# A change to a kernel

A Trainium2 kernel in raw Bass. Each change is traced through the code before it is run; then its result is given, and at the end why.

## The inputs

The reference program's inputs, by name, type and shape:

~~~text
x: float32 [8, 256, 512]
ctx_2048: float32 [8, 256, 512]
mask_BxS2_ff1: float32 [8, 256]
L0_xattn_Wq: float32 [512, 512]
L0_xattn_bq: float32 [512]
L0_xattn_Wk: float32 [512, 512]
L0_xattn_bk: float32 [512]
L0_xattn_Wv: float32 [512, 512]
L0_xattn_bv: float32 [512]
L0_xattn_Wqf: float32 [64, 32]
L0_xattn_Wkf: float32 [64, 32]
L0_xattn_Wo: float32 [512, 512]
L0_xattn_bo: float32 [512]
L0_ffn_w_gate: float32 [2048, 512]
L0_ffn_w_up: float32 [2048, 512]
L0_ffn_w_down: float32 [512, 2048]
L0_ffn_subln_weight: float32 [2048]
~~~

## The kernel

This version passes the check below. Parts that the changes do not touch are left out, as marked.

~~~python
from contextlib import ExitStack
import concourse.bass as bass
from concourse import mybir
F32 = mybir.dt.float32
F16 = mybir.dt.float16
BF16 = mybir.dt.bfloat16
I16 = mybir.dt.int16
I16 = mybir.dt.int16
I8 = mybir.dt.int8
ALU = mybir.AluOpType
ACT = mybir.ActivationFunctionType
AX_X = mybir.AxisListType.X
RADD = bass.bass_isa.ReduceOp.add
P = 128
B, S, H = 8, 256, 512
NH, HD, FD, FF = 16, 32, 64, 2048
T = B * S
NT = T // P
GT = 4
G = NT // GT
GN = GT * P
BPG = GN // S
TPB = S // P
KC = H // P
PAIRS = NH // 2
FK = FF // P
NC = 3 * KC
ROUND = 1.5 * 2.0 ** 23
CW = FF // 2
NCH = NC * FF // CW
CPM = NCH // 3
KVW = 2 * HD + 2
XT = 3
STATS2_AT = range(3, 9)
LARGEST2_AT, SCALE2_AT, QUANTISE2_AT, CUBES2_AT = 9, 10, (10, 11), 11
NB = FF // 512
PAIRED = 3
EARLY = 12
LAG = 3
HALVED = NT - 2
QUAD = P // HD
W_SCALE = 16.0
F_SCALE = 4.0
KV_DOWN = 2.0 ** -8
DEN_SCALE = W_SCALE * F_SCALE * 4.0
LN_EPS, SUB_EPS, CLIP_EPS, DEN_EPS = 1e-5, 1e-6, 1e-5, 1e-8
def units(text):
    return [(u[0], int(u[1:])) for u in text.split()]
TURNS = [
    units(
        "F0 F1 F2 F3 F4 F5 F6 F7 Q0 Q1 S0 S1 S2 S3 "
        "R0 R1 R2 R3 Q2 Q3 K0 V0 R4 R5 R6 R7 K1 K2 "
        "N0 N1 K3 N2 N3 N4 N5 V1 V2 W0 N6 N7 V3 "),
# ... lines 54 to 69 left out
LAST_BANKS = {"O1": 4, "R0": 0, "R1": 1, "R2": 2, "R3": 3, "O2": 5, "R4": 0, "R5": 1, "R6": 6, "R7": 7,
              "O3": 4, "N0": 0, "N1": 1, "N2": 6, "N3": 7, "N4": 6, "N5": 7, "N6": 6, "N7": 7,
              "P0": 6, "P1": 7, "P2": 6, "P3": 7}
ACT_AFTER = [
# ... lines 74 to 141 left out
DVE_AFTER = [
# ... lines 143 to 181 left out
DVE_LATER = {14: (("quant2", 1),), 18: (("cubes2",),)}
STAGES = {
# ... lines 184 to 194 left out
PER = {s: sum(1 for u in TURNS[1] if u[0] == s) for s in STAGES}
OWN = [s for s in STAGES if s != "G"]
def turn(o):
    found = []
    for s, i in TURNS[o]:
        stage, g = {"O": ("O", o - 1), "P": ("O", o), "G": ("G", 0), "K": ("K", o + 1), "V": ("V", o + 1)}.get(s, (s, o))
        found.append((stage, g, i))
    return found
def gate_bank(u):
    return 2 * ((u + 1) % PAIRED)
def lay_out():
    bank, before, held = {}, {}, {}
# ... lines 207 to 211 left out
        for at, u in zip(TURNS[o], turn(o)):
# ... lines 213 to 224 left out
BANK, BEFORE = lay_out()
class Chain:
    def __init__(self, eng, sem):
        self.eng, self.sem, self.base, self.turn, self.per, self.n = eng, sem, 0, None, 0, 0
    def start(self, turn=None, per=0, turns=1):
        self.turn, self.per, self.n, self.turns = turn, per, 0, turns
    def end(self):
        assert self.turn is None or self.n == self.per, (self.n, self.per)
        self.base += self.n * self.turns
    def __call__(self, instruction):
        self.n += 1
        instruction.then_inc(self.sem, 1)
        at = self.base + self.n
        if self.turn is not None:
            at = self.turn * self.per + at
        self.eng.wait_ge(self.sem, at)
def layer_kernel(nc, x, ctxT, maskT, wqT, wkT, wvT, woT, wqfT, wkfT, bqT, bkT, bv, bo, wffn, sublnw, out):
    with ExitStack() as top:
        def keep(name, shape, dt=F32):
            return top.enter_context(nc.sbuf_tensor(name, shape, dt))
        ps = top.enter_context(nc.psum_tensor("ps", [P, 8, 512], F32))
# ... lines 246 to 254 left out
        xqb_ok = top.enter_context(nc.semaphore("xqb_ok"))
        xqT_in = [top.enter_context(nc.semaphore(f"xqT_in_{k}")) for k in range(XT)]
        ln2 = SecondLN(keep, lambda name: top.enter_context(nc.semaphore(name)), xs, xq, xmax)
        layer(nc, ps, xs, tern, area, ln2, wmean, x, ctxT, maskT, wqT, wkT, wvT, woT, wqfT, wkfT,
              bqT, bkT, bv, bo, wffn, xq, xqb, xqT, xqb_ok, xqT_in, xmax, sublnw, out)
def layer(nc, ps, xs, tern, area, ln2, wmean, x, ctxT, maskT, wqT, wkT, wvT, woT, wqfT, wkfT,
          bqT, bkT, bv, bo, wffn, xq, xqb, xqT, xqb_ok, xqT_in, xmax, sublnw, out):
    with ExitStack() as ctx:
        def sb(name, shape, dt=F32):
            return ctx.enter_context(nc.sbuf_tensor(name, shape, dt))
        def sem(name):
            return ctx.enter_context(nc.semaphore(name))
# ... lines 267 to 280 left out
        fl = sb("fl", [P, 8 * GN], F16)
# ... lines 282 to 316 left out
        RAW = NC * FF // 2 // CW
# ... lines 318 to 361 left out
        def split_x(n):
            return o2[:, n % 2, :] if n in (2, 3) else xn2[:, n % 2, :]
        def normed(n):
            return o32[:, n - 1, :] if n in (1, 2) else xn[:, :]
        def landed(n):
            return 16 * (n // 2 + 1)
        def raw_place(m, j):
            if m == 0:
                return j, 1
            if m == 1:
                return (CPM + j // 2, 1) if j % 2 else (CPM // 2 + j // 2, 2)
            return CPM + j % 4, 2 if j >= CPM // 2 else 3
        SUM_ORDER = ((0, 1, 2, 3, 4, 5, 6, 7), (1, 3, 5, 7, 0, 2, 4, 6), (4, 5, 6, 7, 0, 1, 2, 3))
        def chunk_source(c):
            m, j = divmod(c, CPM)
            if m == 2 and j >= CPM // 2:
                return again[j - CPM // 2]
            return raw[:, raw_place(m, j)[0]]
        R2 = 4
        HALF = FF // 2
        w32 = w16[:, :, :, :].rearrange("p k c n -> p (k c n)").bitcast(F32)
        subln = w32[:, 0:FF]
# ... lines 384 to 386 left out
        acts = (w32[:, FF:2 * FF], fh[:, :].bitcast(F32))
        actg = (v16[:, :, :, :, :].rearrange("p k t a n -> p (k t a n)").bitcast(F32)[:, 0:FF], fl[:, :].bitcast(F32))
        aq = [b.rearrange("p k n -> p (k n)").bitcast(BF16) for b in (xn2[:, :, :], o2[:, :, :])]
        aqT = [b.bitcast(BF16).rearrange("p c (k n) -> p (c k) n", n=P) for b in (
            ctxh[:, :, :], ctxl[:, :, :], xT[:, 0:KC, :])]
# ... lines 392 to 397 left out
        qs, dq = sb("qs", [P, NT]), sb("dq", [P, NT])
        amax = sb("amax", [P, NT, 2])
        mx, inv = sb("mx", [P, 1]), sb("inv", [P, 1])
        var, nt, frstd = sb("var", [P, 2]), sb("nt", [P, 2]), sb("rstdf", [P, 2])
        eps = sb("eps", [P, 1])
        subln_in = sem("subln_in")
        G_filled, U_filled, relu_ok, relu2_ok = sem("G_filled"), sem("U_filled"), sem("relu_ok"), sem("relu2_ok")
        acts_ok, actg_ok, ssq_ok = sem("acts_ok"), sem("actg_ok"), sem("ssq_ok")
        cube_ok, sd_ok, qs_ok = sem("cube_ok"), sem("sd_ok"), sem("qs_ok")
        scaled_ok, aq_ok = sem("scaled_ok"), sem("aq_ok")
        D_filled, res_ok = sem("D_filled"), sem("res_ok")
        aqT_in = [sem(f"aqT_in_{k}") for k in range(LAG)]
        last_aq_ok = sem("last_aq_ok")
        last_aqT_in = [[sem(f"last_aqT_in_{s}_{h}") for h in range(2)] for s in range(2)]
        out_done = [sem(f"out_done_{k}") for k in range(2)]
        ffn_chain = sem("ffn_chain")
        gate_w = [tern[:, c, :] for c in range(KC)]
        up_w = [tern[:, KC + c, :] for c in range(KC)]
        down_w = tern[:, 2 * KC:3 * KC, :].rearrange("p c (k n) -> p (c k) n", n=H)
        out_dram = out.rearrange("(t p) h -> t p h", p=P)
        def gate_acc(u):
            return ps[:, gate_bank(u), :]
        def up_acc(u):
            return ps[:, gate_bank(u) + 1, :]
        def down_bank(s):
            return ps[:, 6 + s % 2, :]
        def landed_in(s, ring):
            return 16 * (s // ring + 1)
        block = ctx.enter_context(nc.Block())
        @block.sync
        def _(sp):
# ... lines 429 to 448 left out
            def raw_chunk(m, j):
                slot = raw_place(m, j)[0]
                sp.dma_start(raw[:, slot], wffn[m * CPM + j]).then_inc(raw_in[slot], 16)
            def raw_up_odd(k):
                sp.wait_ge(w_low, 2)
                raw_chunk(1, 2 * k + 1)
            def raw_up_even(k):
                sp.wait_ge(rounded, CPM // 2 + k + 1)
                raw_chunk(1, 2 * k)
            def raw_down_late(k):
                sp.wait_ge(rounded, CPM + 2 * k + 2)
                raw_chunk(2, CPM // 2 + k)
            def raw_down_early(k):
                sp.wait_ge(weighed, 2 * CPM + k + 1)
                raw_chunk(2, k)
            def raw_down_again(k):
                if k < 2:
                    sp.wait_ge(filled["V"], G * GT)
                else:
                    sp.wait_ge(filled["Q"], G * KC)
                sp.dma_start(again[k], wffn[2 * CPM + CPM // 2 + k]).then_inc(again_in[k], 16)
            def load_x(o):
                if o < G:
                    sp.dma_start(xs[:, o * GT:(o + 1) * GT, :], x_dram[o]).then_inc(x_in[o], 16)
            def load_context(o):
                if o < G:
                    sp.wait_ge(ctx_split, o * KC)
                    sp.dma_start(ctxf, ctx_dram[o]).then_inc(ctx_in[o], 16)
            def turn_x(o, t):
                if o == G:
                    return
                n = o * GT + t
                if o > 0:
                    sp.wait_ge(filled["Q"], o * KC)
                sp.wait_ge(feat_ok, 1)
                sp.wait_ge(xn_split, n + 1)
                sp.dma_start_transpose(xT[:, :, t * P:t * P + P], split_x(n)).then_inc(xT_in[n % 2], 16)
            def turn_o(o, t):
                n = o * GT + t
                sp.wait_ge(wk_low, KC)
                if o > 0:
                    sp.wait_ge(filled["O"], (o - 1) * GT + t + 1)
                sp.wait_ge(o_split, n + 1)
                sp.dma_start_transpose(oT[:, :, t * P:t * P + P], o2[:, n % 2, :]).then_inc(oT_in[n % 2], 16)
# ... lines 493 to 548 left out
            raw_down_again(0)
            sp.dma_start(subln, sublnw.rearrange("(a n) -> a n", a=1).broadcast_to((P, FF))).then_inc(subln_in, 16)
            raw_down_again(1)
            raw_down_again(2)
# ... lines 553 to 557 left out
            def store(t):
                sp.wait_ge(res_ok, t + 1)
                sp.dma_start(out_dram[t], res[:, t % 2, :]).then_inc(out_done[t % 2], 16)
            for s in range(NT + LAG + 1):
                if s > LAG and s != NT:
                    store(s - LAG - 1)
                j = s + 2
                if j < NT:
                    sp.wait_ge(xqb_ok, j + 1)
                    if j >= XT:
                        sp.wait_ge(U_filled, NB * (j - XT + 1))
                    sp.dma_start_transpose(xqT[:, j % XT], xqb[:, j % 2, :]).then_inc(xqT_in[j % XT], 16)
                if s > HALVED and s <= NT:
                    t = s - 1
                    sp.wait_ge(D_filled, t - LAG + 1)
                    for h in ((0, 1) if t < NT - 1 else (1, 0)):
                        if t < NT - 1:
                            sp.wait_ge(aq_ok, HALVED + h + 1)
                        else:
                            sp.wait_ge(last_aq_ok, 2 - h)
                        sp.dma_start_transpose(aqT[t % LAG][:, FK // 2 * h:FK // 2 * h + FK // 2],
                                               aq[t % 2][:, HALF * h:HALF * h + HALF])\
                            .then_inc(last_aqT_in[t - HALVED][h], 16)
                    if s == NT:
                        store(s - LAG - 1)
                elif 1 <= s <= HALVED:
                    sp.wait_ge(aq_ok, s)
                    if s > LAG:
                        sp.wait_ge(D_filled, s - LAG)
                    sp.dma_start_transpose(aqT[(s - 1) % LAG], aq[(s - 1) % 2])\
                        .then_inc(aqT_in[(s - 1) % LAG], 16)
            for k in range(2):
                sp.wait_ge(out_done[k], 16 * NT // 2)
        @block.gpsimd
        def _(pool):
            nc.gpsimd.memset(featf, 0.0).then_inc(feat_zero, 1)
            nc.gpsimd.memset(magic[:, 0:1], ROUND).then_inc(magic_ok, 1)
            nc.gpsimd.memset(magic[:, 1:2], -ROUND).then_inc(magic_ok, 1)
            nc.gpsimd.memset(zero[:, :], 0.0).then_inc(magic_ok, 1)
            nc.gpsimd.memset(ones[:, :], 1.0).then_inc(magic_ok, 1)
            nc.gpsimd.memset(eps[:, :], SUB_EPS).then_inc(magic_ok, 1)
            nc.gpsimd.memset(kvf[:, :, :, :], 0.0).then_inc(kv_zero, 1)
            def mask_columns(o):
                if o == G:
                    return
                if o > 0:
                    pool.wait_ge(filled["S"], o * 2 * BPG)
                for m, v in ((maskh, vh), (maskl, vl)):
                    nc.gpsimd.tensor_copy(v[:, :, :, 2 * HD], m[:, o * GT:o * GT + GT].unsqueeze(2)
                                          .broadcast_to((P, GT, PAIRS))).then_inc(mask_cols, 1)
            def context_high(o):
                if o == G:
                    return
                pool.wait_ge(ctx_in[o], 16)
                pool.wait_ge(filled["K"], o * KC)
                pool.wait_ge(filled["V"], o * GT)
                pool.wait_ge(magic_ok, 3)
                nc.gpsimd.tensor_tensor(ctxh[:, 0, :], ctxf[:, 0, :], zero[:, :].broadcast_to((P, GN)), ALU.add)\
                    .then_inc(ctx_high, 1)
                for c in range(1, KC):
                    nc.gpsimd.tensor_scalar(ctxh[:, c, :], ctxf[:, c, :], 1.0, 0.0, ALU.mult, ALU.add)\
                        .then_inc(ctx_high, 1)
            def context_low(o):
                if o == G:
                    return
                for c in range(KC):
                    pool.wait_ge(ctx_high, o * KC + c + 1)
                    nc.gpsimd.tensor_tensor(ctxl[:, c, :], ctxf[:, c, :], ctxh[:, c, :], ALU.subtract)\
                        .then_inc(ctx_split, 1)
            def add_bias(o, t):
                pool.wait_ge(bo_in, 16)
                pool.wait_ge(xn_ok, o * GT + t + 1)
                xt = xs[:, o * GT + t, :]
                nc.gpsimd.tensor_tensor(xt, xt, bob[:, :], ALU.add).then_inc(xb_ok, 1)
            def x_tile(o, t):
                n = o * GT + t
                pool.wait_ge(xn_ok, n + 1)
                if n > 3:
                    pool.wait_ge(xT_in[n % 2], landed(n - 2))
                pool.wait_ge(magic_ok, 3)
                x, both = normed(n), split_x(n)
                nc.gpsimd.tensor_tensor(both[:, 0:H], x, zero[:, :].broadcast_to((P, H)), ALU.add).then_inc(xn_high, 1)
                pool.wait_ge(xn_high, n + 1)
                nc.gpsimd.tensor_tensor(both[:, H:2 * H], x, both[:, 0:H], ALU.subtract).then_inc(xn_split, 1)
            def o_tile(o, t):
                n = o * GT + t
                pool.wait_ge(drained["N"], 2 * n + 2)
                if n > 1:
                    pool.wait_ge(oT_in[n % 2], landed(n - 2))
                else:
                    pool.wait_ge(xT_in[n % 2], landed(GT - 2 + n))
                nc.gpsimd.tensor_tensor(o2[:, n % 2, 0:H], o32[:, n % 2, :], zero[:, :].broadcast_to((P, H)), ALU.add)\
                    .then_inc(o_high, 1)
                pool.wait_ge(o_high, n + 1)
                nc.gpsimd.tensor_tensor(o2[:, n % 2, H:2 * H], o32[:, n % 2, :], o2[:, n % 2, 0:H], ALU.subtract)\
                    .then_inc(o_split, 1)
            def kv_low(o):
                pool.wait_ge(kv_high, o + 1)
                nc.gpsimd.tensor_tensor(kvl[:, :], kvf[:, :], kvh[:, :], ALU.subtract).then_inc(kv_split, 1)
            for t in range(GT):
                x_tile(0, t)
# ... lines 659 to 711 left out
            mask_columns(3)
            def whole(s):
                if s > 1:
                    pool.wait_ge(aqT_in[(s - 2) % LAG], landed_in(s - 2, LAG))
                low = actg[s % 2].bitcast(I16).rearrange("p (n k) -> p n k", k=2)[:, :, 0]
                width = FF if s < HALVED else HALF
                for h in range(FF // width):
                    pool.wait_ge(scaled_ok, s + h + 1)
                    part = slice(width * h, width * h + width)
                    nc.gpsimd.tensor_copy(aq[s % 2][:, part], low[:, part]).then_inc(aq_ok, 1)
            def subln_quarter(s, c):
                if c == 0 and s + 2 < NT:
                    j = s + 2
                    pool.wait_ge(xqT_in[s % XT], landed_in(s, XT))
                    pool.wait_ge(quantised, j // 2 + 1)
                    nc.gpsimd.tensor_copy(xqb[:, j % 2, :], xq[:, j, :]).then_inc(xqb_ok, 1)
                if s == 0 and c == 0:
                    pool.wait_ge(subln_in, 16)
                    pool.wait_ge(filled["S"], G * 2 * BPG)
                if c == 0 and s > 1:
                    pool.wait_ge(aq_ok, s - 1)
                q = slice(512 * c, 512 * c + 512)
                pool.wait_ge(acts_ok, NB * s + c + 1)
                nc.gpsimd.tensor_tensor(actg[s % 2][:, q], acts[s % 2][:, q], subln[:, q], ALU.mult)\
                    .then_inc(actg_ok, 1)
                if c == 3 and s > 0:
                    whole(s - 1)
            add_bias(3, 0)
            kv_low(3)
            add_bias(3, 1)
            add_bias(3, 2)
            add_bias(3, 3)
            subln_quarter(0, 0)
            o_tile(3, 0)
            o_tile(3, 1)
            subln_quarter(0, 1)
            o_tile(3, 2)
            subln_quarter(0, 2)
            subln_quarter(0, 3)
            o_tile(3, 3)
            for s in range(1, NT):
                for c in range(NB):
                    subln_quarter(s, c)
        @block.scalar
        def _(act):
            for c in range(KC):
                act.wait_ge(wk_in[c], 16)
                nc.scalar.activation(wh["k"][:, c], wf["k"][:, c], ACT.Copy, scale=W_SCALE).then_inc(wk_high, 1)
                act.wait_ge(ctx0_in[c], 16)
                nc.scalar.activation(ctxh[:, c], ctxf[:, c], ACT.Copy).then_inc(ctx_high, 1)
            def weight(n):
                act.wait_ge(w_in[n], 16)
                nc.scalar.activation(wh[n][:, :, :], wf[n], ACT.Copy, scale=W_SCALE).then_inc(w_high, 1)
            def hi(stage, count, out, in_, func, **kw):
                act.wait_ge(filled[stage], count)
                nc.scalar.activation(out, in_, func, **kw).then_inc(high[stage], 1)
            def hi_k(o, m):
                hi("K", o * KC + m + 1, qkTh[:, m, :], ps[:, BANK["K", o, m], :], ACT.Identity, bias=bqk[:, 0, m:m + 1])
            def hi_v(o, t):
                hi("V", o * GT + t + 1, vh[:, t, :, 0:2 * HD],
                   ps[:, BANK["V", o, t], :].rearrange("p (a e) -> p a e", a=PAIRS),
                   ACT.Copy, scale=masks[:, o * GT + t:o * GT + t + 1])
            def root(var, ready, to, done, count):
                act.wait_ge(ready, count)
                nc.scalar.activation(to[:, :], var[:, :], ACT.Sqrt).then_inc(done, 1)
            def normalise(o, t):
                n = o * GT + t
                act.wait_ge(rstd_ok, o + 1)
                if n > 2:
                    act.wait_ge(xn_split, n if n > GT - 1 else 1)
                nc.scalar.activation(normed(n), xs[:, n, :], ACT.Identity, bias=shift[:, t:t + 1],
                                     scale=rstd[:, t:t + 1]).then_inc(xn_ok, 1)
# ... lines 784 to 800 left out
            def weigh(m, n):
                slot, uses = raw_place(m, SUM_ORDER[m][n])
                if m == 0 and n == 0:
                    act.wait_ge(w_low, 1)
                act.wait_ge(raw_in[slot], 16 * uses)
                c = m * CPM + n
                if c > 0:
                    act.wait_ge(weighed, c)
                nc.scalar.activation(junk, raw[:, slot], ACT.Abs, accum_out=wsum[:, c:c + 1]).then_inc(weighed, 1)
            def chunk(c):
# ... lines 811 to 821 left out
                nc.scalar.activation(ternh[:, c, :], wst[:, 0], ACT.Sign, bias=magic[:, 1:2]).then_inc(signed, 1)
            def extra(o, what, at):
                if what == "kvh":
                    act.wait_ge(drained["S"], (o + 1) * 2 * BPG)
# ... lines 826 to 840 left out
            def quarter(s, c):
                u = NB * s + c
                act.wait_ge(G_filled, u + 1)
                if u >= 2:
                    act.wait_ge(relu2_ok, u - 1)
                nc.scalar.activation(relu[:, u % 2, :], gate_acc(u), ACT.Relu).then_inc(relu_ok, 1)
                act.wait_ge(relu_ok, u + 1)
                if u >= R2:
                    act.wait_ge(acts_ok, u - R2 + 1)
                nc.scalar.activation(relu2[:, u % R2, :], relu[:, u % 2, :], ACT.Square).then_inc(relu2_ok, 1)
            def squares(s):
                act.wait_ge(acts_ok, NB * s + NB)
                if s > 0:
                    act.wait_ge(ssq_ok, s)
                nc.scalar.activation(square, acts[s % 2], ACT.Square, accum_out=ssq[:, s:s + 1])\
                    .then_inc(ssq_ok, 1)
            def root_of_sum(s):
                act.wait_ge(magic_ok, 5)
                act.wait_ge(cube_ok, max(1, s // GT))
                act.wait_ge(ssq_ok, s + 1)
                nc.scalar.activation(fsd[:, s:s + 1], ssq[:, s:s + 1], ACT.Sqrt, bias=eps[:, :],
                                     scale=cube2[:, s:s + 1]).then_inc(sd_ok, 1)
            def scaled(s):
                act.wait_ge(qs_ok, s + 1)
                width = FF if s < HALVED else HALF
                for at in range(0, FF if s < NT - 1 else HALF, width):
                    part = actg[s % 2][:, at:at + width]
                    nc.scalar.activation(part, part, ACT.Identity, bias=magic[:, 0:1], scale=qs[:, s:s + 1])\
                        .then_inc(scaled_ok, 1)
            def step(s, c):
                quarter(s, c)
                if c == 0 and s > 0:
                    squares(s - 1)
                    root_of_sum(s - 1)
                if c == (2 if s <= HALVED else 3) and s > 0:
                    scaled(s - 1)
                if c == 3 and s == LARGEST2_AT:
                    root(ln2.var, ln2.var_ok, ln2.sd, ln2.sd_ok, G)
            for o in range(G):
                for at, (stage, g, i) in zip(TURNS[o], turn(o)):
                    if stage in "FQRKV":
# ... lines 882 to 892 left out
                        elif stage == "R":
                            act.wait_ge(filled["S"], g * 2 * BPG + (2 if i < QUAD else 4))
                            hi("R", g * PAIRS + i + 1, qf[0][:, i, :], acc, ACT.Relu)
                        elif stage == "K":
# ... lines 897 to 911 left out
        def _(dve):
            link, flink = Chain(dve, dve_chain), Chain(dve, ffn_chain)
            for c in range(KC):
                dve.wait_ge(wk_high, c + 1)
                nc.vector.scalar_tensor_tensor(out=wl["k"][:, c], in0=wf["k"][:, c], scalar=W_SCALE,
                                               in1=wh["k"][:, c], op0=ALU.mult, op1=ALU.subtract).then_inc(wk_low, 1)
                dve.wait_ge(ctx_high, c + 1)
                nc.vector.tensor_tensor(ctxl[:, c], ctxf[:, c], ctxh[:, c], ALU.subtract).then_inc(ctx_split, 1)
            def weight(n, count):
                dve.wait_ge(w_high, count)
                nc.vector.scalar_tensor_tensor(out=wl[n][:, :, :], in0=wf[n], scalar=W_SCALE,
                                               in1=wh[n][:, :, :], op0=ALU.mult, op1=ALU.subtract)\
                    .then_inc(w_low, 1)
            def low(stage, count, out, in0, in1, scalar, op0):
                dve.wait_ge(high[stage], count)
                nc.vector.scalar_tensor_tensor(out=out, in0=in0, scalar=scalar, in1=in1, op0=op0,
                                               op1=ALU.subtract).then_inc(drained[stage], 1)
            def low_k(o, m):
                low("K", o * KC + m + 1, qkTl[:, m, :], ps[:, BANK["K", o, m], :], qkTh[:, m, :], bqk[:, 0, m:m + 1],
                    ALU.add)
            def low_v(o, t):
                low("V", o * GT + t + 1, vl[:, t, :, 0:2 * HD],
                    ps[:, BANK["V", o, t], :].rearrange("p (a e) -> p a e", a=PAIRS),
                    vh[:, t, :, 0:2 * HD], masks[:, o * GT + t:o * GT + t + 1], ALU.mult)
            def first_stats(o):
                if o > 0:
                    dve.wait_ge(x_in[o], 16)
                for t in range(GT):
                    if o == 0:
                        dve.wait_ge(x0_in[t], 16)
                    nc.vector.bn_stats(st[:, t, :], xs[:, o * GT + t, :])
                mean_and_variance(nc, dve, link, st, mv, lnv, ln_var)
            def first_ln(o):
                dve.wait_ge(ln_sd, o + 1)
                newton(nc, link, sd, lnv, nt0, rstd)
                nc.vector.scalar_tensor_tensor(out=shift[:, :], in0=mv[:, :, 0], scalar=-1.0, in1=rstd[:, :],
                                               op0=ALU.mult, op1=ALU.mult).then_inc(rstd_ok, 1)
            for c in range(KC):
                dve.wait_ge(wv_high, c + 1)
                nc.vector.scalar_tensor_tensor(out=wl["v"][:, c], in0=wf["v"][:, c], scalar=W_SCALE,
                                               in1=wh["v"][:, c], op0=ALU.mult, op1=ALU.subtract).then_inc(wv_low, 1)
            first_stats(0)
            dve.wait_ge(feat_high, 1)
            nc.vector.scalar_tensor_tensor(out=featl[:, :, :], in0=featf, scalar=F_SCALE, in1=feath[:, :, :],
                                           op0=ALU.mult, op1=ALU.subtract).then_inc(feat_ok, 1)
            first_ln(0)
            dve.wait_ge(small_in, 5 * 16)
            nc.vector.tensor_scalar(bqk[:, :, :], bqk[:, :, :], W_SCALE, None, ALU.mult).then_inc(bias_ok, 1)
            nc.vector.tensor_scalar(bvb[:, :, :], bvb[:, :, :], KV_DOWN, None, ALU.mult).then_inc(bias_ok, 1)
            link(nc.vector.tensor_scalar(maskh[:, :], masks[:, :], W_SCALE, None, ALU.mult))
            nc.vector.scalar_tensor_tensor(out=maskl[:, :], in0=masks[:, :], scalar=W_SCALE, in1=maskh[:, :],
                                           op0=ALU.mult, op1=ALU.subtract).then_inc(bias_ok, 2)
            dve.wait_ge(bias_ok, 4)
            for m in range(KC):
# ... lines 966 to 1003 left out
            def added(o, i):
                n = o * GT + i
                dve.wait_ge(filled["O"], n + 1)
                dve.wait_ge(xb_ok, n + 1)
                nc.vector.scalar_tensor_tensor(out=xs[:, n, :], in0=ps[:, BANK["O", o, i], :], scalar=1.0 / W_SCALE,
                                               in1=xs[:, n, :], op0=ALU.mult, op1=ALU.add).then_inc(drained["O"], 1)
            def weight_scale(m):
                dve.wait_ge(filled["W"], m + 1)
                link(nc.vector.reduce_sum(wmean[:, m:m + 1], ps[:, BANK["W", m, 0], 0:CPM], AX_X))
                link(nc.vector.tensor_scalar(wmean[:, m:m + 1], wmean[:, m:m + 1], 1.0 / (H * FF), CLIP_EPS,
                                             ALU.mult, ALU.max))
                nc.vector.reciprocal(winv[:, m:m + 1], wmean[:, m:m + 1]).then_inc(winv_ok, 1)
# ... lines 1016 to 1037 left out
            def cubes(c):
                flink(nc.vector.tensor_tensor(cube[:, c], xmax[:, c], xmax[:, c], ALU.mult))
                flink(nc.vector.tensor_tensor(cube[:, c], cube[:, c], xmax[:, c], ALU.mult))
                flink(nc.vector.tensor_scalar(cube[:, c], cube[:, c], k3[:, 0:1], None, ALU.mult))
                flink(nc.vector.tensor_tensor(cube2[:, c], cube[:, c], cube[:, c], ALU.mult))
                i = nc.vector.tensor_scalar(cube2[:, c], cube2[:, c], 1.0 / FF, None, ALU.mult)
                i.then_inc(cube_ok, 1)
            def multiply(s, c):
                u = NB * s + c
                dve.wait_ge(relu2_ok, u + 1)
                dve.wait_ge(U_filled, u + 1)
                nc.vector.tensor_tensor(acts[s % 2][:, 512 * c:512 * c + 512], relu2[:, u % R2, :],
                                        up_acc(u), ALU.mult).then_inc(acts_ok, 1)
            def largest(s, h):
                dve.wait_ge(actg_ok, NB * s + 2 * h + 2)
                return nc.vector.tensor_reduce(amax[:, s, h:h + 1],
                                               actg[s % 2][:, HALF * h:HALF * h + HALF], AX_X,
                                               ALU.max, apply_absolute_value=True)
            def quantiser(s):
                col = slice(s, s + 1)
                flink(largest(s, 1))
                flink(nc.vector.scalar_tensor_tensor(out=mx[:, :], in0=amax[:, s, 0:1], scalar=amax[:, s, 1:2],
                                                    in1=cube[:, col], op0=ALU.max, op1=ALU.mult))
                dve.wait_ge(sd_ok, s + 1)
                flink(nc.vector.scalar_tensor_tensor(out=top[:, col], in0=fsd[:, col], scalar=CLIP_EPS,
                                                    in1=mx[:, :], op0=ALU.mult, op1=ALU.max))
                flink(nc.vector.reciprocal(inv[:, :], top[:, col]))
                nc.vector.tensor_scalar(qs[:, col], inv[:, :], 127.0, cube[:, col], ALU.mult, ALU.mult)\
                    .then_inc(qs_ok, 1)
            def result_scales(pair):
                flink(nc.vector.tensor_tensor(var[:, :], ssq[:, pair], cube2[:, pair], ALU.mult))
                flink(nc.vector.tensor_scalar(var[:, :], var[:, :], SUB_EPS, None, ALU.add))
                newton(nc, flink, fsd[:, pair], var, nt, frstd)
                flink(nc.vector.scalar_tensor_tensor(out=dq[:, pair], in0=frstd[:, :], scalar=down_scale[:, 0:1],
                                                    in1=top[:, pair], op0=ALU.mult, op1=ALU.mult))
            def whole_last():
                s = NT - 1
                dve.wait_ge(aqT_in[(s - 2) % LAG], landed_in(s - 2, LAG))
                first, second = actg[s % 2][:, 0:HALF], actg[s % 2][:, HALF:FF]
                dve.wait_ge(qs_ok, s + 1)
                flink(nc.vector.tensor_scalar(second, second, qs[:, s:s + 1], ROUND, ALU.mult, ALU.add))
                nc.vector.tensor_scalar(aq[s % 2][:, HALF:FF], second, ROUND, None, ALU.subtract)\
                    .then_inc(last_aq_ok, 1)
                dve.wait_ge(scaled_ok, s + 2)
                nc.vector.tensor_scalar(aq[s % 2][:, 0:HALF], first, ROUND, None, ALU.subtract)\
                    .then_inc(last_aq_ok, 1)
            def result(s):
                dve.wait_ge(D_filled, s + 1)
                if s > 1:
                    dve.wait_ge(out_done[s % 2], landed_in(s - 2, 2))
                nc.vector.scalar_tensor_tensor(out=res[:, s % 2, :], in0=down_bank(s), scalar=dq[:, s:s + 1],
                                               in1=xs[:, s, :], op0=ALU.mult, op1=ALU.add).then_inc(res_ok, 1)
            def last_group(s):
                if s in STATS2_AT:
                    for n in (2 * STATS2_AT.index(s), 2 * STATS2_AT.index(s) + 1):
                        ln2.statistic(nc, G - 1, *divmod(n, 3))
                if s == LARGEST2_AT:
                    ln2.largest(nc, dve, flink)
# ... lines 1096 to 1101 left out
                    cubes(slice(NT - GT, NT))
            def first_scales():
                flink(nc.vector.tensor_tensor(k3[:, :], wmean[:, 0:1], wmean[:, 0:1], ALU.mult))
                flink(nc.vector.tensor_scalar(k3[:, :], k3[:, :], wmean[:, 1:2], 127.0 ** -3, ALU.mult, ALU.mult))
                nc.vector.tensor_scalar(down_scale[:, :], wmean[:, 2:3], 1.0 / 127.0, None, ALU.mult)
                cubes(slice(0, NT - 2 * GT))
            def step(s, c):
                if s < NT:
                    multiply(s, c)
                if c == 0:
                    if 1 <= s <= NT:
                        quantiser(s - 1)
                    if s > LAG:
                        result(s - LAG - 1)
                    if s == NT:
                        whole_last()
                    last_group(s)
                if c == 2:
                    if s in range(2, NT + 1, 2):
                        result_scales(slice(s - 2, s))
                if c == 3 and s < NT:
                    largest(s, 0)
            for o in range(G):
                for at, (stage, g, i) in zip(TURNS[o], turn(o)):
                    acc = ps[:, BANK[stage, g, i], :]
                    if stage == "F":
                        t, h = divmod(i, 2)
                        parts = [k[:, t].rearrange("p (j h n) -> p j h n", j=2, h=2)[:, :, h] for k in kf]
                        low("F", g * 2 * GT + i + 1, parts[1], acc.rearrange("p (j n) -> p j n", j=2), parts[0],
                            0.0, ALU.max)
                    elif stage == "Q":
                        low("Q", g * KC + i + 1, qkTl[:, i, :], acc, qkTh[:, i, :], bqk[:, 1, i:i + 1], ALU.add)
                    elif stage == "S" and i % 2 == 1:
# ... lines 1135 to 1157 left out
        def _(pe):
            def products(acc, pairs, first=True, last=True):
                for n, (a, b) in enumerate(pairs):
                    mm = nc.tensor.matmul(acc, a, b, start=first and n == 0, stop=last and n == len(pairs) - 1)
                return mm
            def split(a, b):
                return [(a[0], b[0]), (a[0], b[1]), (a[1], b[0])]
            def channels_first(n, src, c, m):
                return split([w[:, c, m * P:(m + 1) * P] for w in (wh[n], wl[n])], [s[:, c, :] for s in src])
            def tokens_first(n, src, c, t):
                return split([s[:, c, t * P:(t + 1) * P] for s in src], [w[:, c, :] for w in (wh[n], wl[n])])
            def bank_free(stage, o, i):
                for before, group, index in BEFORE[stage, o, i]:
                    pe.wait_ge(winv_ok if before == "W" else drained[before], group * PER[before] + index + 1)
            def key_features(o, t):
                for h in range(2):
                    bank_free("F", o, 2 * t + h)
                pe.wait_ge(feat_ok, 1)
                pe.wait_ge(drained["K"], o * KC + KC)
                terms = ((qkTh, feath), (qkTl, feath), (qkTh, featl))
                for c in range(KC):
# ... lines 1179 to 1187 left out
            def query_features(o, j):
                for r in range(QUAD):
                    bank_free("R", o, QUAD * j + r)
                pe.wait_ge(drained["Q"], o * KC + 2 * j + 2)
                terms = ((feath, qkTh), (feath, qkTl), (featl, qkTh))
                for n, (f, q) in enumerate(terms):
# ... lines 1194 to 1201 left out
            def gate_up(s, c):
                u = NB * s + c
                pe.wait_ge(xqT_in[s % XT], landed_in(s, XT))
                pe.wait_ge(signed, 2 * CPM)
                if u < PAIRED:
                    bank_free("G", 0, u)
                for weights, acc, free, fill in ((gate_w, gate_acc(u), relu_ok, G_filled),
                                                 (up_w, up_acc(u), acts_ok, U_filled)):
                    if u >= PAIRED:
                        pe.wait_ge(free, u - PAIRED + 1)
                    for k in range(KC):
                        mm = nc.tensor.matmul(acc, xqT[:, s % XT, k, :], weights[k][:, 512 * c:512 * c + 512],
                                              start=(k == 0), stop=(k == KC - 1))
                    mm.then_inc(fill, 1)
            def down(s):
                if s < HALVED:
                    pe.wait_ge(aqT_in[s % LAG], landed_in(s, LAG))
                if s >= 2:
                    pe.wait_ge(res_ok, s - 1)
                else:
                    pe.wait_ge(signed, NCH)
                    pe.wait_ge(drained["O"], G * GT)
                order = range(FK) if s < NT - 1 else [*range(FK // 2, FK), *range(FK // 2)]
                for n, k in enumerate(order):
                    if s >= HALVED and n % (FK // 2) == 0:
                        pe.wait_ge(last_aqT_in[s - HALVED][k // (FK // 2)], 16)
                    mm = nc.tensor.matmul(down_bank(s), aqT[s % LAG][:, k, :], down_w[:, k, :],
                                          start=(n == 0), stop=(n == FK - 1))
                mm.then_inc(D_filled, 1)
            def unit(stage, o, i):
                if stage == "F":
                    if i % 2 == 0:
                        key_features(o, i // 2)
                    return
                if stage == "R":
                    if i % QUAD == 0:
                        query_features(o, i // QUAD)
                    return
# ... lines 1240 to 1244 left out
                if stage == "K":
                    pe.wait_ge(ctx_split, (o + 1) * KC)
                    mm = products(ps_bank, [x for c in range(KC) for x in channels_first("k", (ctxh, ctxl), c, i)])
                elif stage == "Q":
                    pe.wait_ge(w_low, 1)
                    for k in range(2):
                        pe.wait_ge(xT_in[k], landed(o * GT + 2 + k))
                    mm = products(ps_bank, [x for c in range(KC) for x in channels_first("q", xTs, c, i)])
                elif stage == "V":
                    pe.wait_ge(ctx_split, (o + 1) * KC)
                    mm = products(ps_bank, [x for c in range(KC) for x in tokens_first("v", (ctxh, ctxl), c, i)])
                elif stage == "O":
                    pe.wait_ge(w_low, 2)
                    pe.wait_ge(oT_in[i % 2], landed(o * GT + i))
                    mm = products(ps_bank, [x for c in range(KC) for x in tokens_first("o", oTs, c, i)])
                elif stage == "W":
                    pe.wait_ge(weighed, (o + 1) * CPM)
                    pe.wait_ge(magic_ok, 4)
                    mm = nc.tensor.matmul(ps_bank[:, 0:CPM], ones[:, :], wsum[:, o * CPM:(o + 1) * CPM],
                                          start=True, stop=True)
                elif stage == "S":
                    b, j = divmod(i, 2)
                    pe.wait_ge(drained["F"], o * 2 * GT + 2 * TPB * (b + 1))
                    pe.wait_ge(drained["V"], o * GT + TPB * (b + 1))
                    pe.wait_ge(mask_cols, o * 2 + 2)
                    for k in range(4):
                        a = 4 * j + k
# ... lines 1272 to 1275 left out
                elif stage == "N":
                    t, j = divmod(i, 2)
                    pe.wait_ge(kv_split, o + 1)
                    pe.wait_ge(drained["R"], o * PAIRS + 4 * j + 4)
                    for k in range(4):
                        a = 4 * j + k
# ... lines 1282 to 1284 left out
            for c in range(KC):
                pe.wait_ge(wk_low, c + 1)
                pe.wait_ge(ctx_split, c + 1)
                for m in range(KC):
                    mm = products(ps[:, BANK["K", 0, m], :], channels_first("k", (ctxh, ctxl), c, m),
                                  c == 0, c == KC - 1)
                    if c == KC - 1:
                        mm.then_inc(filled["K"], 1)
            pe.wait_ge(wv_low, KC)
            for t in range(GT):
                products(ps[:, BANK["V", 0, t], :], [x for c in range(KC) for x in
# ... lines 1296 to 1304 left out
def mean_and_variance(nc, dve, link, stats, means, var, ready):
    dve.drain()
    for t in range(GT):
        i = nc.vector.bn_aggr(means[:, t, :], stats[:, t, :])
    link(i)
    nc.vector.tensor_scalar(var[:, :], means[:, :, 1], LN_EPS, None, ALU.add).then_inc(ready, 1)
class SecondLN:
    def __init__(self, keep, sem, xs, xq, xmax):
        self.xs, self.xq, self.xmax = xs, xq, xmax
        self.stats = keep("ln2_stats", [P, GT, 6])
        self.means = keep("ln2_means", [P, GT, 2])
        self.var, self.sd = keep("ln2_var", [P, GT]), keep("ln2_sd", [P, GT])
        self.t, self.rstd = keep("ln2_t", [P, GT]), keep("ln2_rstd", [P, GT])
        self.ends = keep("ln2_ends", [P, 2, GT])
        self.qscale = keep("ln2_qscale", [P, GT])
        self.var_ok, self.sd_ok = sem("ln2_var_ok"), sem("ln2_sd_ok")
    def statistics(self, nc, dve, g, o, t):
        dve.drain()
        tile = self.xs[:, bass.ds(g * GT + (o * GT + t), 1), :]
        nc.vector.bn_stats(self.stats[:, t, :], tile)
        nc.vector.tensor_reduce(self.ends[:, 0, t:t + 1], tile, AX_X, ALU.max)
        nc.vector.tensor_reduce(self.ends[:, 1, t:t + 1], tile, AX_X, ALU.min)
    def statistic(self, nc, g, t, j):
        tile = self.xs[:, g * GT + t, :]
        if j == 0:
            nc.vector.bn_stats(self.stats[:, t, :], tile)
        else:
            nc.vector.tensor_reduce(self.ends[:, j - 1, t:t + 1], tile, AX_X, (ALU.max, ALU.min)[j - 1])
    def largest(self, nc, dve, link):
        ends, mean = self.ends, self.means[:, :, 0]
        mean_and_variance(nc, dve, link, self.stats, self.means, self.var, self.var_ok)
        nc.vector.tensor_tensor(ends[:, 0, :], ends[:, 0, :], mean, ALU.subtract)
        link(nc.vector.tensor_tensor(ends[:, 1, :], mean, ends[:, 1, :], ALU.subtract))
        link(nc.vector.tensor_tensor(ends[:, 0, :], ends[:, 0, :], ends[:, 1, :], ALU.max))
    def scale(self, nc, dve, link, g, o):
        ends, q = self.ends, self.qscale
        dve.wait_ge(self.sd_ok, g + (o + 1))
        newton(nc, link, self.sd, self.var, self.t, self.rstd)
        link(nc.vector.tensor_tensor(ends[:, 0, :], ends[:, 0, :], self.rstd[:, :], ALU.mult))
        nc.vector.tensor_scalar(self.xmax[:, bass.ds(g * GT + o * GT, GT)], ends[:, 0, :], CLIP_EPS, None, ALU.max)
        link(nc.vector.tensor_scalar(ends[:, 1, :], ends[:, 0, :], CLIP_EPS, None, ALU.max))
        link(nc.vector.reciprocal(q[:, :], ends[:, 1, :]))
        link(nc.vector.scalar_tensor_tensor(out=q[:, :], in0=q[:, :], scalar=127.0, in1=self.rstd[:, :],
                                            op0=ALU.mult, op1=ALU.mult))
    def quantise(self, nc, g, o, tiles):
        for t in tiles:
            at = bass.ds(g * GT + (o * GT + t), 1)
            i = nc.vector.tensor_scalar(self.xq[:, at, :], self.xs[:, at, :], self.means[:, t, 0:1],
                                        self.qscale[:, t:t + 1], ALU.subtract, ALU.mult)
        return i
def newton(nc, link, sd, var, t, rstd):
    link(nc.vector.reciprocal(rstd[:, :], sd[:, :]))
    link(nc.vector.tensor_tensor(t[:, :], rstd[:, :], rstd[:, :], ALU.mult))
    link(nc.vector.tensor_tensor(t[:, :], t[:, :], var[:, :], ALU.mult))
    link(nc.vector.tensor_scalar(t[:, :], t[:, :], -0.5, 1.5, ALU.mult, ALU.add))
    link(nc.vector.tensor_tensor(rstd[:, :], rstd[:, :], t[:, :], ALU.mult))
def kernel(**inputs):
# ... lines 1362 to 1365 left out
    def cols(v):
        return np.ascontiguousarray(v.reshape(-1, P).T)
    def blocks(w):
        return w.reshape(KC, P, FF // CW, CW).transpose(0, 2, 1, 3).reshape(CPM, P, CW)
    def paired(w):
        return w.reshape(2, 2, QUAD, HD, -1).transpose(0, 2, 1, 3, 4).reshape(H, -1)
# ... lines 1372 to 1384 left out
    aps = {k: nc.dram_tensor(f"in_{k}", v.shape, F32, kind="ExternalInput").ap() for k, v in arrays.items()}
    out = nc.dram_tensor("out", (T, H), F32, kind="ExternalOutput").ap()
# ... lines 1387 to 1390 left out
~~~

## The check

Each version is built for the chip and then run in the instruction-level simulator with its race detector on. The run must end, and the outputs must be finite and agree with the reference within bounds. A version can fail by a data race, a semaphore race, a deadlock, NaN or inf, wrong values, a read of memory that it has not written, or a refusal by the build. The simulator fills memory that was never written with NaN and refuses most reads of bytes that still belong to an earlier tile. The race detector takes semaphore waits and drains, with what follows from them, as order. Queue order serves between TensorE's matmuls and transposes, except in the row-tile case below; on another engine it does not order a compute instruction's write after an earlier compute instruction's read, whatever the distance. It also counts as data races, when nothing orders them, two engines on one PSUM bank and 32-partition quadrant, reads included; two matmuls from different row tiles of one tiling mode into one bank and quadrant; and two Pool instructions in which different Q7 cores both read or both write the same 16 partitions, the cores being counted from each operand's start partition. A wait on an engine's compute instruction covers its earlier compute instructions. Most reads of SBUF or PSUM bytes last written under another tensor's name are refused, padding included.

## Change 1, to the kernel above

~~~diff
--- before.py
+++ after.py
@@ -38,6 +38,7 @@
 EARLY = 12
 LAG = 3
 HALVED = NT - 2
+LAST_PARTS = ((FF // 2, FF // 4), (3 * FF // 4, FF // 4), (0, FF // 2))
 QUAD = P // HD
 W_SCALE = 16.0
 F_SCALE = 4.0
@@ -407,8 +408,8 @@
         scaled_ok, aq_ok = sem("scaled_ok"), sem("aq_ok")
         D_filled, res_ok = sem("D_filled"), sem("res_ok")
         aqT_in = [sem(f"aqT_in_{k}") for k in range(LAG)]
-        last_aq_ok = sem("last_aq_ok")
-        last_aqT_in = [[sem(f"last_aqT_in_{s}_{h}") for h in range(2)] for s in range(2)]
+        last_actg_ok, last_aq_ok = sem("last_actg_ok"), sem("last_aq_ok")
+        last_aqT_in = [[sem(f"last_aqT_in_{s}_{h}") for h in range(2 + s)] for s in range(2)]
         out_done = [sem(f"out_done_{k}") for k in range(2)]
         ffn_chain = sem("ffn_chain")
         gate_w = [tern[:, c, :] for c in range(KC)]
@@ -570,14 +571,14 @@
                 if s > HALVED and s <= NT:
                     t = s - 1
                     sp.wait_ge(D_filled, t - LAG + 1)
-                    for h in ((0, 1) if t < NT - 1 else (1, 0)):
+                    parts = ((0, HALF), (HALF, HALF)) if t < NT - 1 else LAST_PARTS
+                    for h, (at, width) in enumerate(parts):
                         if t < NT - 1:
                             sp.wait_ge(aq_ok, HALVED + h + 1)
                         else:
-                            sp.wait_ge(last_aq_ok, 2 - h)
-                        sp.dma_start_transpose(aqT[t % LAG][:, FK // 2 * h:FK // 2 * h + FK // 2],
-                                               aq[t % 2][:, HALF * h:HALF * h + HALF])\
-                            .then_inc(last_aqT_in[t - HALVED][h], 16)
+                            sp.wait_ge(last_aq_ok, h + 1)
+                        sp.dma_start_transpose(aqT[t % LAG][:, at // P:(at + width) // P],
+                                               aq[t % 2][:, at:at + width]).then_inc(last_aqT_in[t - HALVED][h], 16)
                     if s == NT:
                         store(s - LAG - 1)
                 elif 1 <= s <= HALVED:
@@ -750,8 +751,9 @@
             subln_quarter(0, 3)
             o_tile(3, 3)
             for s in range(1, NT):
-                for c in range(NB):
+                for c in range(NB if s < NT - 1 else NB - 1):
                     subln_quarter(s, c)
+            whole(NT - 2)
         @block.scalar
         def _(act):
             for c in range(KC):
@@ -1049,15 +1051,25 @@
                 nc.vector.tensor_tensor(acts[s % 2][:, 512 * c:512 * c + 512], relu2[:, u % R2, :],
                                         up_acc(u), ALU.mult).then_inc(acts_ok, 1)
             def largest(s, h):
-                dve.wait_ge(actg_ok, NB * s + 2 * h + 2)
+                dve.wait_ge(actg_ok, min(NB * s + 2 * h + 2, NB * NT - 1))
+                if s == NT - 1 and h == 1:
+                    dve.wait_ge(last_actg_ok, 1)
                 return nc.vector.tensor_reduce(amax[:, s, h:h + 1],
                                                actg[s % 2][:, HALF * h:HALF * h + HALF], AX_X,
                                                ALU.max, apply_absolute_value=True)
+            def last_quarter():
+                s = NT - 1
+                q = slice(FF - 512, FF)
+                dve.wait_ge(acts_ok, NB * NT)
+                nc.vector.tensor_tensor(actg[s % 2][:, q], acts[s % 2][:, q], subln[:, q], ALU.mult)\
+                    .then_inc(last_actg_ok, 1)
             def quantiser(s):
                 col = slice(s, s + 1)
                 flink(largest(s, 1))
                 flink(nc.vector.scalar_tensor_tensor(out=mx[:, :], in0=amax[:, s, 0:1], scalar=amax[:, s, 1:2],
                                                     in1=cube[:, col], op0=ALU.max, op1=ALU.mult))
+                if s == NT - 1:
+                    result(s - LAG)
                 dve.wait_ge(sd_ok, s + 1)
                 flink(nc.vector.scalar_tensor_tensor(out=top[:, col], in0=fsd[:, col], scalar=CLIP_EPS,
                                                     in1=mx[:, :], op0=ALU.mult, op1=ALU.max))
@@ -1073,14 +1085,15 @@
             def whole_last():
                 s = NT - 1
                 dve.wait_ge(aqT_in[(s - 2) % LAG], landed_in(s - 2, LAG))
-                first, second = actg[s % 2][:, 0:HALF], actg[s % 2][:, HALF:FF]
                 dve.wait_ge(qs_ok, s + 1)
-                flink(nc.vector.tensor_scalar(second, second, qs[:, s:s + 1], ROUND, ALU.mult, ALU.add))
-                nc.vector.tensor_scalar(aq[s % 2][:, HALF:FF], second, ROUND, None, ALU.subtract)\
-                    .then_inc(last_aq_ok, 1)
-                dve.wait_ge(scaled_ok, s + 2)
-                nc.vector.tensor_scalar(aq[s % 2][:, 0:HALF], first, ROUND, None, ALU.subtract)\
-                    .then_inc(last_aq_ok, 1)
+                for at, width in LAST_PARTS:
+                    part = actg[s % 2][:, at:at + width]
+                    if at > 0:
+                        flink(nc.vector.tensor_scalar(part, part, qs[:, s:s + 1], ROUND, ALU.mult, ALU.add))
+                    else:
+                        dve.wait_ge(scaled_ok, s + 2)
+                    nc.vector.tensor_scalar(aq[s % 2][:, at:at + width], part, ROUND, None, ALU.subtract)\
+                        .then_inc(last_aq_ok, 1)
             def result(s):
                 dve.wait_ge(D_filled, s + 1)
                 if s > 1:
@@ -1111,7 +1124,7 @@
                 if c == 0:
                     if 1 <= s <= NT:
                         quantiser(s - 1)
-                    if s > LAG:
+                    if s > LAG and s != NT:
                         result(s - LAG - 1)
                     if s == NT:
                         whole_last()
@@ -1119,6 +1132,8 @@
                 if c == 2:
                     if s in range(2, NT + 1, 2):
                         result_scales(slice(s - 2, s))
+                if c == 3 and s == NT - 1:
+                    last_quarter()
                 if c == 3 and s < NT:
                     largest(s, 0)
             for o in range(G):
@@ -1221,10 +1236,14 @@
                 else:
                     pe.wait_ge(signed, NCH)
                     pe.wait_ge(drained["O"], G * GT)
-                order = range(FK) if s < NT - 1 else [*range(FK // 2, FK), *range(FK // 2)]
-                for n, k in enumerate(order):
-                    if s >= HALVED and n % (FK // 2) == 0:
-                        pe.wait_ge(last_aqT_in[s - HALVED][k // (FK // 2)], 16)
+                parts = ((0, FF),)
+                if s >= HALVED:
+                    parts = ((0, HALF), (HALF, HALF)) if s < NT - 1 else LAST_PARTS
+                order = [(k, h, k == at // P) for h, (at, width) in enumerate(parts)
+                         for k in range(at // P, (at + width) // P)]
+                for n, (k, h, first) in enumerate(order):
+                    if s >= HALVED and first:
+                        pe.wait_ge(last_aqT_in[s - HALVED][h], 16)
                     mm = nc.tensor.matmul(down_bank(s), aqT[s % LAG][:, k, :], down_w[:, k, :],
                                           start=(n == 0), stop=(n == FK - 1))
                 mm.then_inc(D_filled, 1)
~~~

### Trace

1. Hunks in diff order.
 - `LAST_PARTS` = ((1024,512),(1536,512),(0,1024)).
 - Semaphores: `last_actg_ok` is new, and `last_aqT_in` has 2 entries for tile 14 and 3 for tile 15.
 - SP: tile 15 is transposed in three parts from `aq[1]` into `aqT[0]`.
 - Pool: tile 15 loses quarter 3, and `whole(NT - 2)` moves behind the loop.
 - DVE `largest`: the wait is capped at 63, plus `last_actg_ok`. `last_quarter` is a new DVE write of `actg[1][:, 1536:2048]`.
 - DVE `quantiser(15)` calls `result(12)`, and `step(16, 0)` no longer does. `whole_last` runs over three parts.
 - DVE `step(15, 3)` calls `last_quarter()` before `largest(15, 0)`.
 - PE `down`: the order and waits follow the parts.

2. Constants: T = 2048, NT = 16, HALVED = 14, NB = 4, FF = 2048, HALF = 1024, FK = 16, LAG = 3. Tile 15 has slot 15 % 2 = 1 in `acts`, `actg` and `aq`, and 15 % 3 = 0 in `aqT`.

3. SP and PE parts. SP at s = 16 has t = 15 and waits `D_filled` 13, which means `down(12)`, the previous user of `aqT[0]`. It then waits `last_aq_ok` 1, 2, 3. The chunk ranges are 8:12, 12:16 and 0:8, and the sources are columns 1024:1536, 1536:2048 and 0:1024. Each transpose has its own semaphore reaching 16. PE's `order` lists k = 8..11 with h = 0, 12..15 with h = 1 and 0..7 with h = 2. `first` is true at k = 8, 12 and 0, so each part is waited for once. For s = 14 the parts are (0,1024) and (1024,1024), with `first` at 0 and 8. For s < 14 the `last_aqT_in` wait is skipped. start and stop stay at n = 0 and 15. All 16 chunks are covered once.

4. Pool's `whole(14)`. It formerly ran inside `subln_quarter(15, 3)`; it now runs after `subln_quarter(15, 2)`. It waits `aqT_in[0]` for tile 12 and `scaled_ok` 15 and 16. `scaled_ok` stands at 14 after tiles 0..13, tile 14 adds two, and tile 15 adds one to make 17, which is `s + 2` in `whole_last`. `aq_ok` reaches 16, which SP reads as 15 and 16. The counts agree.

5. `actg_ok` now ends at 63. `largest(15, 0)` waits min(62, 63) = 62. `largest(15, 1)` waits 63 and `last_actg_ok` 1. `largest(14, 1)` waits 60. All are reachable, and quarter 3 is read only after DVE's own completion is waited for.

6. Does moving `result(12)` deadlock or use an unready scale? `quantiser(15)` runs in `step(16, 0)`. `result(12)` waits `D_filled` 13 and `out_done[0]` at 16 * 6 = 96, which is the store of tile 10 issued by SP at s = 14. `dq[:, 12]` comes from `result_scales(12:14)` at `step(14, 2)`. The skipped call at s = 16 was the same `result(12)`, so `res_ok` still counts each tile once. SP's `store(12)` needs `res_ok` 13, already given by then. No cycle shows.

7. `whole_last`: the wait for `aqT_in[1]` at `landed_in(13, 3)` = 80 protects `aq[1]` from the transpose of tile 13. Parts at 1024 and 1536 are scaled in place with `flink`, then rounded. The part at 0 waits for Act's `scaled_ok` 17. The arithmetic per column is unchanged.

8. `last_quarter` operands. `acts_ok` 64 is the completion of `multiply(15, 3)`, so `acts[1]` quarter 3 is ready. `subln` was loaded under `subln_in`, which Pool waited for before its first product; DVE has waited for Pool's `actg_ok`, so that load is ordered. Both inputs and the output are F32 in SBUF, which VectorE can access.

9. Who else touches `actg[1][:, 1536:2048]` before that write? Tile 13 used the same slot. Its users are Pool's product, DVE's `largest(13, 1)`, Act's `scaled(13)` in place, and Pool's `whole(13)`. Since 13 < HALVED, `whole(13)` reads all 2048 columns through `low = actg[s % 2].bitcast(I16)...` in one `tensor_copy`, which increments `aq_ok` to 14. For Pool's own overwrite the guard is `if c == 0 and s > 1: pool.wait_ge(aq_ok, s - 1)`, which is 14 at s = 15. The new DVE writer has no such line.

10. Is the guard inherited through an earlier DVE wait? `whole(13)` is issued by `subln_quarter(14, 3)` after the product that makes `actg_ok` 60. DVE's largest `actg_ok` wait before `last_quarter` is `largest(14, 1)` in `step(15, 0)`, exactly 60, one instruction short. The value 61 would carry Pool's wait on `aq_ok` 14, but the wait for 62 is in `largest(15, 0)`, which `step` places after `last_quarter()`.

11. Does Act carry it? `multiply(15, 3)` waits `relu2_ok` 64. Act up to `quarter(15, 3)` has run `scaled(13)` at `step(14, 2)`, which settles Act's write of the slot. Its waits are `G_filled`, `relu_ok`, `relu2_ok`, `acts_ok`, `ssq_ok`, `cube_ok` and `qs_ok`; none follows `whole(13)`. `sd_ok` 15 comes from the same stream.

12. Does PE or SP carry it? `U_filled` 64 needs `gate_up(15, 3)`, whose `xqT_in` for tile 15 was started by SP at s = 13 from `xqb_ok` 16, incremented by Pool in `subln_quarter(13, 0)`, before `whole(13)`. `relu_ok` and `acts_ok` bring back Act and DVE. `result(11)` in `step(15, 0)` needs `D_filled` 12 and the store of tile 9, both tied to earlier Pool work. `aq_ok` 14 goes through SP at s = 14 to `down(13)`. PE's closing loop is among the left-out lines; only a `down(13)` placed before `gate_up(15, 3)` would supply the order. The printed pacing, `result(s - LAG - 1)` and an `aqT` ring of three, points to `down(12)` in that step instead.

13. Step 8 thus settled the reads, but not the overwrite. Pool's copy of tile 13 and DVE's product for tile 15 touch the same bytes on two engines. The Trainium skill's architecture page says engines run in parallel and synchronise only through semaphores, so nothing makes the read finish first. In a slow Pool schedule the write could also corrupt tile 13's low halves.

14. Ranking: the counts, parts, moved result and deadlock suspicions close. The write-after-read on `actg[1]` quarter 3 stays open on the printed lines, with the unseen PE loop as the one remaining chance of an order. The forecast is a data race between `whole(13)` and `last_quarter`.

Verdict before the run: it fails with a data race (chance of passing: 14 in 100).

### Result

The version failed with a data race.

~~~text
RaceCondition: Single-core race (core 0)
WRITE(fl) without proper synchronization with prior op READ(fl) which is Pool instruction #218, but this WRITE is only synchronized with Pool instructions through #217.
Prior Instruction I-913 :  PL TensorCopy wait:S[scaled_ok]>=14 out=[dt.bfloat16@o2_set:[[2048, 128], [1, 2048]]] in=[dt.int16@fl_set:[[4096, 128], [2, 2048]]]  update:S[aq_ok]++1
Current Instruction I-3473 : DVE TensorTensor wait:S[acts_ok]>=64 out=[dt.float32@fl_set+1536:[[2048, 128], [1, 512]]] in=[dt.float32@fh_set+1536:[[2048, 128], [1, 512]], dt.float32@w16_set+1536:[[8192, 128], [1, 512]]] op=AluOpType.mult  update:S[last_actg_ok]++1
~~~

## Trying a fix

Steps 9 and 10 found this: Pool instruction #218, waiting `scaled_ok` 14, is `whole(13)`; #217 is the product behind `actg_ok` 60; I-3473 is `last_quarter`. The DVE writer needs its own wait for `aq_ok` 14, the guard that Pool's quarter 0 applies.

~~~diff
--- before.py
+++ after.py
@@ -1061,4 +1061,5 @@
                 s = NT - 1
                 q = slice(FF - 512, FF)
+                dve.wait_ge(aq_ok, s - 1)
                 dve.wait_ge(acts_ok, NB * NT)
                 nc.vector.tensor_tensor(actg[s % 2][:, q], acts[s % 2][:, q], subln[:, q], ALU.mult)\
~~~

With s = 15 the wait is for 14, which `whole(13)` alone completes; it also carries Act's `scaled(13)`. That copy needs only `scaled_ok` 14 and the transpose of tile 11, neither of which waits for this product, so no cycle arises. The later increments to 15 and 16 follow the counted ones on Pool. What remains is a second fault hidden in the moved `result(12)` or the three parts, whose printed counts agree. Chance of passing: 89 in 100.

The patched version passed the check.

The run confirms that waiting for `aq_ok` 14 orders the product after `whole(13)` in the simulator; the patched version was not run on a chip. The patch cures the fault: the product and the DVE instructions queued behind it now start only after that copy. The forecast's "needs only" is too narrow: Pool's queue also puts the product behind `actg_ok` 60 first. Moving `largest(15, 0)` ahead of `last_quarter()` would be another place to mend; no run tested it.

## Why change 1 failed

The rule, from the check's text, is that between two engines the detector counts only semaphore waits and drains, and what follows from them, as order. Before the change Pool did every such product itself, from tile 2 on behind its own `aq_ok` wait. A chip can be harmed too: the Trainium skill's architecture page calls unsynchronised access by independent engines a real hazard, and an early write would give tile 13 wrong quantised values.

The trace in hindsight. The forecast was right, by the true cause. Steps 9 and 10 decided it. Recounted, 60, 61, 62, 63, 80, 96 and `scaled_ok` 17 hold.

Step 11's "Its waits are" list is incomplete: `root_of_sum` also waits `magic_ok` 5 and the root of `ln2` waits `ln2.var_ok`. Neither follows `whole(13)`, so its conclusion stands.

Step 12 left open whether the left-out PE loop puts `down(13)` before `gate_up(15, 3)`. The failing run settles that no order reached DVE. The patched version's pass after one added wait settles the doubts of steps 3 to 8 for the simulator.

To carry over. When a write into a reused buffer moves to another engine, carry over the wait that protects the slot's previous reader, unless the new engine's other waits already give that order. Check whether they cover that reader itself or stop at an instruction before it.
